# Moving the low-half split of the routed-expert gate and up weights from the vector engine to GpSimd, and rescheduling the high-half pieces on ScalarE

A Trainium2 kernel in raw Bass, reviewed for correctness before it was run.

## The reference

~~~python
import numpy as np
import jax
import jax.numpy as jnp
def _softmax(x, axis=-1):
    return jax.nn.softmax(x, axis=axis)
def _gelu(x):
    return jax.nn.gelu(x, approximate=True)
def _silu(x):
    return jax.nn.silu(x)
def _sigmoid(x):
    return jax.nn.sigmoid(x)
def _layernorm(x, axis=-1, eps=1e-05):
    m = jnp.mean(x, axis=axis, keepdims=True)
    v = jnp.var(x, axis=axis, keepdims=True)
    return (x - m) / jnp.sqrt(v + eps)
def _scatter_add(tgt, idx, src, axis=0):
    return tgt.at[idx].add(src)
def _segment_sum(src, seg, n):
    return jax.ops.segment_sum(src, seg, n)
kernel_name = 'mk_vit_tower_cls_d1_tok_img768_r4_64a31e'
def setup_inputs(seed: int=0):
    np.random.seed(seed)
    _w = jnp.asarray
    def _rec_inputs():
        import jax
        import jax.numpy as jnp
        _rk = jax.random.key(seed)
        x = 1.64766e-05 + 1.00005 * jax.random.normal(jax.random.fold_in(_rk, 1), (4, 3, 512, 192), jnp.float32)
        cls_tok = 0.02 * jax.random.normal(jax.random.fold_in(_rk, 5), (1, 1, 192), jnp.float32)
        return (x, cls_tok)
    x, cls_tok = _rec_inputs()
    def _L0_tok_setup():
        import jax, jax.numpy as jnp
        import numpy as np
        NUM_BANDS = 6
        D_MODEL = 192
        B, N = (2, 512)
        IN_FEATURES = 3 * NUM_BANDS * 2 * D_MODEL
        key = jax.random.key(seed)
        k_xyz, k_w = jax.random.split(key)
        xyz = jax.random.normal(k_xyz, (B, 3, N, D_MODEL), dtype=jnp.float32)
        freq_bands = 2.0 ** jnp.linspace(0.0, NUM_BANDS - 1, NUM_BANDS).astype(jnp.float32)
        bound = 1.0 / np.sqrt(IN_FEATURES)
        W = jax.random.uniform(k_w, (D_MODEL, IN_FEATURES), dtype=jnp.float32, minval=-bound, maxval=bound)
        return {'xyz': xyz, 'freq_bands': freq_bands, 'W': W}
    _L0_tok_all = _L0_tok_setup()
    _L0_tok_in = {k: v for k, v in _L0_tok_all.items() if k in ('freq_bands', 'W')}
    del _L0_tok_all
    def _L0_attn_setup():
        import jax, jax.numpy as jnp
        import numpy as np
        B, L, D, M = (1, 512, 192, 64)
        key = jax.random.key(seed)
        ks = jax.random.split(key, 9)
        def w(k, shape):
            return jax.random.normal(k, shape, jnp.float32) * shape[0] ** (-0.5)
        x = jax.random.normal(ks[0], (B, L, D), jnp.float32)
        Wq = w(ks[1], (D, M))
        Wk = w(ks[2], (D, M))
        Wv = w(ks[3], (D, D))
        Wf = w(ks[4], (D, M))
        bf = jnp.zeros((M,), jnp.float32)
        Wo = w(ks[5], (D, D))
        gamma = jnp.ones((D,), jnp.float32)
        beta = jnp.zeros((D,), jnp.float32)
        return {'x': x, 'Wq': Wq, 'Wk': Wk, 'Wv': Wv, 'Wf': Wf, 'bf': bf, 'Wo': Wo, 'gamma': gamma, 'beta': beta}
    _L0_attn_all = _L0_attn_setup()
    _L0_attn_in = {k: v for k, v in _L0_attn_all.items() if k in ('Wq', 'Wk', 'Wv', 'Wf', 'bf', 'Wo', 'gamma', 'beta')}
    del _L0_attn_all
    def _L0_ffn_setup():
        import jax, jax.numpy as jnp
        import numpy as np
        B, S, D = (4, 256, 192)
        E = 8
        H = 192
        HS = 768
        TOPK_ROUTED = 2
        key = jax.random.key(seed)
        ks = jax.random.split(key, 10)
        w = lambda k, shape: jax.random.normal(k, shape, dtype=jnp.float32) * 0.02
        return {'x': jax.random.normal(ks[0], (B, S, D), dtype=jnp.float32), 'router_w': w(ks[1], (D, E)), 'w_gate': w(ks[2], (E, D, H)), 'w_up': w(ks[3], (E, D, H)), 'w_down': w(ks[4], (E, H, D)), 'ws_gate': w(ks[5], (D, HS)), 'ws_up': w(ks[6], (D, HS)), 'ws_down': w(ks[7], (HS, D)), 'sg_w': w(ks[8], (D, 1)), 'sg_b': jnp.zeros((1,), jnp.float32)}
    _L0_ffn_all = _L0_ffn_setup()
    _L0_ffn_in = {k: v for k, v in _L0_ffn_all.items() if k in ('router_w', 'w_gate', 'w_up', 'w_down', 'ws_gate', 'ws_up', 'ws_down', 'sg_w', 'sg_b')}
    del _L0_ffn_all
    return {'x': x, 'cls_tok': cls_tok, 'L0_tok_freq_bands': _L0_tok_in['freq_bands'], 'L0_tok_W': _L0_tok_in['W'], 'L0_attn_Wq': _L0_attn_in['Wq'], 'L0_attn_Wk': _L0_attn_in['Wk'], 'L0_attn_Wv': _L0_attn_in['Wv'], 'L0_attn_Wf': _L0_attn_in['Wf'], 'L0_attn_bf': _L0_attn_in['bf'], 'L0_attn_Wo': _L0_attn_in['Wo'], 'L0_attn_gamma': _L0_attn_in['gamma'], 'L0_attn_beta': _L0_attn_in['beta'], 'L0_ffn_router_w': _L0_ffn_in['router_w'], 'L0_ffn_w_gate': _L0_ffn_in['w_gate'], 'L0_ffn_w_up': _L0_ffn_in['w_up'], 'L0_ffn_w_down': _L0_ffn_in['w_down'], 'L0_ffn_ws_gate': _L0_ffn_in['ws_gate'], 'L0_ffn_ws_up': _L0_ffn_in['ws_up'], 'L0_ffn_ws_down': _L0_ffn_in['ws_down'], 'L0_ffn_sg_w': _L0_ffn_in['sg_w'], 'L0_ffn_sg_b': _L0_ffn_in['sg_b']}
def reference(x, cls_tok, L0_tok_freq_bands, L0_tok_W, L0_attn_Wq, L0_attn_Wk, L0_attn_Wv, L0_attn_Wf, L0_attn_bf, L0_attn_Wo, L0_attn_gamma, L0_attn_beta, L0_ffn_router_w, L0_ffn_w_gate, L0_ffn_w_up, L0_ffn_w_down, L0_ffn_ws_gate, L0_ffn_ws_up, L0_ffn_ws_down, L0_ffn_sg_w, L0_ffn_sg_b):
    import jax
    import jax.numpy as jnp
    def _L0_tok_ref(xyz, freq_bands, W):
        import jax, jax.numpy as jnp
        import numpy as np
        NUM_BANDS = 6
        D_MODEL = 192
        B, N = (2, 512)
        IN_FEATURES = 3 * NUM_BANDS * 2 * D_MODEL
        b, c, n, d = xyz.shape
        xb = 2.0 * jnp.pi * xyz[..., None] * freq_bands
        feat = jnp.concatenate([jnp.sin(xb), jnp.cos(xb)], axis=-1)
        feat = feat.reshape(b, n, -1)
        return jnp.einsum('bnf,of->bno', feat, W)
    def _L0_attn_ref(x, Wq, Wk, Wv, Wf, bf, Wo, gamma, beta):
        import jax, jax.numpy as jnp
        import numpy as np
        B, L, D, M = (1, 512, 192, 64)
        m_dim = Wq.shape[1]
        scale = m_dim ** (-0.5)
        q = (jax.nn.elu(x @ Wq) + 1.0) * scale
        k = jax.nn.elu(x @ Wk) + 1.0
        v = x @ Wv
        forget = jax.nn.sigmoid(x @ Wf + bf)
        log_f = jnp.log(jnp.clip(forget, 1e-06, None))
        log_f_cum = jnp.clip(jnp.cumsum(log_f, axis=1), -20.0, 20.0)
        exp_neg = jnp.exp(-log_f_cum)
        exp_pos = jnp.exp(log_f_cum)
        kv = k[..., :, None] * v[..., None, :]
        cum_kv = jnp.cumsum(exp_neg[..., None] * kv, axis=1)
        Mstate = exp_pos[..., None] * cum_kv
        z = exp_pos * jnp.cumsum(exp_neg * k, axis=1)
        numerator = jnp.einsum('blm,blmd->bld', q, Mstate)
        denominator = jnp.einsum('blm,blm->bl', q, z)[..., None] + 1e-06
        h = numerator / denominator
        mu = jnp.mean(h, axis=-1, keepdims=True)
        var = jnp.var(h, axis=-1, keepdims=True)
        normed = (h - mu) / jnp.sqrt(var + 1e-05) * gamma + beta
        return normed @ Wo
    def _L0_ffn_ref(x, router_w, w_gate, w_up, w_down, ws_gate, ws_up, ws_down, sg_w, sg_b):
        import jax, jax.numpy as jnp
        import numpy as np
        B, S, D = (4, 256, 192)
        E = 8
        H = 192
        HS = 768
        TOPK_ROUTED = 2
        probs = jax.nn.softmax(x @ router_w, axis=-1)
        gates, idx = jax.lax.top_k(probs, TOPK_ROUTED)
        gates = gates / jnp.sum(gates, axis=-1, keepdims=True)
        n_exp = router_w.shape[1]
        dense_g = jnp.sum(jax.nn.one_hot(idx, n_exp, dtype=x.dtype) * gates[..., None], axis=-2)
        g = jax.nn.silu(jnp.einsum('bsd,edh->bseh', x, w_gate))
        u = jnp.einsum('bsd,edh->bseh', x, w_up)
        expert_out = jnp.einsum('bseh,ehd->bsed', g * u, w_down)
        routed = jnp.einsum('bse,bsed->bsd', dense_g, expert_out)
        shared = jax.nn.silu(x @ ws_gate) * (x @ ws_up) @ ws_down
        alpha = jax.nn.sigmoid(x @ sg_w + sg_b)
        return alpha * shared + (1.0 - alpha) * routed
    h = _L0_tok_ref(x, L0_tok_freq_bands, L0_tok_W)
    h = jnp.concatenate([jnp.broadcast_to(cls_tok, (h.shape[0], 1, h.shape[2])), h], axis=1)
    h = h + _L0_attn_ref(_layernorm(h, axis=-1), L0_attn_Wq, L0_attn_Wk, L0_attn_Wv, L0_attn_Wf, L0_attn_bf, L0_attn_Wo, L0_attn_gamma, L0_attn_beta)
    h = h + _L0_ffn_ref(_layernorm(h, axis=-1), L0_ffn_router_w, L0_ffn_w_gate, L0_ffn_w_up, L0_ffn_w_down, L0_ffn_ws_gate, L0_ffn_ws_up, L0_ffn_ws_down, L0_ffn_sg_w, L0_ffn_sg_b)
    return h
_drawn_inputs = setup_inputs
def setup_inputs(seed=0):
    import zlib
    import numpy as np
    out = dict(_drawn_inputs(seed))
    spreads = {'L0_attn_bf': (0.0, 0.546), 'L0_attn_gamma': (1.0, 0.2), 'L0_attn_beta': (0.0, 0.1)}
    factors = {'L0_attn_Wf': 3.137,
     'L0_ffn_router_w': 8.0,
     'L0_ffn_w_gate': 8.0,
     'L0_ffn_w_up': 8.0,
     'L0_ffn_w_down': 8.0,
     'L0_ffn_ws_gate': 5.451,
     'L0_ffn_ws_up': 5.468,
     'L0_ffn_ws_down': 5.351,
     'L0_ffn_sg_w': 8.0}
    for name, (base, spread) in spreads.items():
        noise = np.random.default_rng([zlib.crc32(name.encode()), seed]).standard_normal(out[name].shape)
        drawn = base * np.exp(spread * noise) if base else spread * noise
        out[name] = jnp.asarray(drawn.astype(out[name].dtype))
    for name, factor in factors.items():
        out[name] = (out[name] * factor).astype(out[name].dtype)
    return out
~~~

## The kernel before

This version passed the check below.

Parts that the change does not touch are left out, as marked.

~~~python
from contextlib import ExitStack
import numpy as np
import concourse.bass as bass
from concourse import mybir
F32 = mybir.dt.float32
F32R = mybir.dt.float32r
BF16 = mybir.dt.bfloat16
I32 = mybir.dt.int32
ALU = mybir.AluOpType
ACT = mybir.ActivationFunctionType
AX_X = mybir.AxisListType.X
P = 128
B = 4
C3 = 3
T = 512
D = 192
DB = D - P
NF = 6
M = 64
NE = 8
HS = 768
NCS = HS // P
NT = T // P
J = C3 * D
JC = J // P
NG = 2 * JC + 1
SLOTS = 3
CLS = 2
NR = NE + 2
NTOK = B * T + CLS
NBLK = B * NT + 1
NQ = B * NCS
NQB = 20
NTILE = (2 * NTOK - NE) // P + NE
XD = D + DB
ROW = XD + 2
C_DEST, C_GATE = XD, XD + 1
GROUPS = (1, 2, 4, 5, 5, 5, 7, 5, 5)
NXS = 22
NYR = 4
EP = 4
SP_ = 2
LNS = 14
TOPS = 12
GSTEPS = 3
PSTEPS = 20
RSQRT_SEED = float(0x5F3759DF)
TWO_PI = float(np.float32(2.0 * np.pi))
HALF_PI = float(np.float32(0.5 * np.pi))
LN_EPS = 1e-5
DEN_EPS = 1e-6
MAX_ODDS = float(np.float32(1e6) - np.float32(1.0))
CLIP = 20.0
FAR = 1e30
TOK = ((0, 1), (2, 3))
DN0, RT, A0, A1, A2 = 3, 4, 5, 6, 7
XT, GU, HT, YB = (5, 6), (0, 1), 7, 2
CLS_UP = (5, 6, 7)
AV_BANK, WO_BANK = (A2, A1), (A1, A0)
Q_X1, Q_QKV, Q_V23, Q_RK3, Q_SCORES, Q_AV, Q_X2, Q_WO, Q_X3, Q_LG, Q_RK = 1, 2, 3, 4, 5, 6, 8, 9, 11, 12, 14
Q_SPLIT = (7, 10, 13, 15)
PACK = {}
for name_, cols_ in (("ident", P), ("causal", P), ("qk_a", 2 * M), ("qk_b", 2 * M), ("ff_a", 2 * M), ("ff_b", 2 * M),
                     ("v_a", D), ("v_b", D), ("neg_bf", 1), ("gb_a", 2), ("gb_b", 2), ("wr", 2 * NR), ("sgb", 1),
                     ("rank", NE), ("o_a", D), ("o_b", D), ("dest", 2 * NBLK), ("iota", NTILE)):
    PACK[name_] = (sum(n for _, n in PACK.values()), cols_)
PACKED = sum(n for _, n in PACK.values())
def build(nc, xT, wT, freqs, cls_tok, packed, wsa, wsb, wds, wea, web, wdea, wdeb, blank, slots, ydram, out):
    with ExitStack() as ctx:
        def sb(name, shape, dt=F32):
            return ctx.enter_context(nc.sbuf_tensor(name, shape, dt))
        def sem(name):
            return ctx.enter_context(nc.semaphore(name))
        with ExitStack() as first:
            w_tok = first.enter_context(nc.sbuf_tensor("w_tok", [P, NG, 2 * 3, D], F32))
            feat = first.enter_context(nc.sbuf_tensor("feat", [P, SLOTS, 6, T], F32))
            x = first.enter_context(nc.sbuf_tensor("x", [P, JC + 1, T], F32))
        e_hi, e_lo, e_b = (sb(n, [P, NE, 2 * D], F32R) for n in ("e_hi", "e_lo", "e_b"))
        sr = sb("sr", [P, 2, D])
        yr = sb("yr", [P, NYR, D])
        with ExitStack() as second:
            raw_a = second.enter_context(nc.sbuf_tensor("raw_a", [P, NE, 2 * D], F32))
            raw_b = second.enter_context(nc.sbuf_tensor("raw_b", [P, NE, 2 * D], F32))
        with ExitStack() as third:
            xs = third.enter_context(nc.sbuf_tensor("xs", [P, NXS, ROW], F32))
            wd_ea = third.enter_context(nc.sbuf_tensor("wd_ea", [P, NE, D], F32))
            wd_eb = third.enter_context(nc.sbuf_tensor("wd_eb", [P, NE, D], F32))
        yin = sb("yin", [P, 2, B, NT, D])
        pad = sb("pad", [P, SLOTS * 6 * T - 2 * B * NT * D])
        s_ring = sb("s_ring", [P, 2, T])
        hid_ring = sb("hid_ring", [P, 3, T])
        pack = sb("pack", [P, PACKED])
        def part(name, lo=0, hi=P):
            c0, n = PACK[name]
            return pack[lo:hi, c0:c0 + n]
        wqk_a, wff_a, wv_a, wo_a, gb_a = (part(n) for n in ("qk_a", "ff_a", "v_a", "o_a", "gb_a"))
        wqk_b, wff_b, wv_b, wo_b = (part(n, DB, P) for n in ("qk_b", "ff_b", "v_b", "o_b"))
        gb_b, neg_bf, sgb = part("gb_b", 0, DB), part("neg_bf"), part("sgb")
        ident, causal = part("ident"), part("causal")
        rank = part("rank")
        iota = part("iota", 0, 1)
        dest = part("dest").bitcast(I32).rearrange("p (c n) -> p c n", c=2)
        wr_raw = part("wr").rearrange("p (h n) -> p h n", h=2)
        wra_hi, wra_lo, wrb = (sb(n, [P, NR], F32R) for n in ("wra_hi", "wra_lo", "wrb"))
        f_col = sb("f_col", [P, NF + 3])
        qk_scale, p_sign = sb("qk_scale", [P, 1]), sb("p_sign", [P, 1])
        half_pi, warm = sb("half_pi", [P, 1]), sb("warm", [P, 1])
# ... lines 108 to 113 left out
        H = sb("H", [P, B, NT, D])
# ... lines 115 to 119 left out
        with nc.sbuf_tensor("r", [P, 7, T], F32) as r:
# ... lines 121 to 128 left out
        with ExitStack() as fourth:
            raw_sa = fourth.enter_context(nc.sbuf_tensor("raw_sa", [P, NCS * 2 * P], F32))
            raw_sb = fourth.enter_context(nc.sbuf_tensor("raw_sb", [P, NCS * 2 * P], F32))
# ... lines 132 to 161 left out
        ps = ctx.enter_context(nc.psum_tensor("ps", [P, 8, 512], F32))
        R_E, R_PHI, R_S, R_P, R_C, R_QK, R_K = range(7)
        at = r[:, 0:4, :]
        xt_b = r[DB:P, R_K, :]
        names = """w_small f_in ws_in wds_in wde_in cls_in blank_in split_hi split_done router_split consts_ok
            n_ready r_raw r_ready sin_ready tok_group
# ... lines 168 to 173 left out
            g_psum u_psum silu_ready hid_ready down_ready out_ready
            eraw_in esplit_hi esplit_done rxt_psum rxh_ready rxl_ready rgu_psum rsilu_ready rhid_ready
            rht_psum rhtr_ready rdn_psum ry_ready hidt_zero
            gc_psum siluc_ready hidc_ready htc_psum htc_ready downc_ready sharedc_ready
            yc_in done_step final_ready finalc_ready out_dma clsout_dma"""
        S = {n: sem(n) for n in names.split()}
        (w_small, f_in, ws_in, wds_in, wde_in, cls_in, blank_in, split_hi, split_done, router_split, consts_ok,
# ... lines 181 to 187 left out
         g_psum, u_psum, silu_ready, hid_ready, down_ready, out_ready,
         eraw_in, esplit_hi, esplit_done, rxt_psum, rxh_ready, rxl_ready, rgu_psum, rsilu_ready, rhid_ready,
         rht_psum, rhtr_ready, rdn_psum, ry_ready, hidt_zero,
         gc_psum, siluc_ready, hidc_ready, htc_psum, htc_ready, downc_ready, sharedc_ready,
# ... lines 192 to 211 left out
        def choice(a):
            TP = width(a)[1]
            lo, hi = (NT, NT + 1) if a == 0 else (0, NT)
            return oh1[0:TP, lo:hi, :], oh2[0:TP, lo:hi, :]
        def alphas(a):
            TP = width(a)[1]
# ... lines 218 to 243 left out
        def _(sp):
            def load_x(b, k):
# ... lines 246 to 248 left out
                else:
                    for half in range(2):
                        sp.dma_start(x[half * DB:(half + 1) * DB, k, :], xT[b, JC * P:J, :]).then_inc(sem_, 16)
            def load_wt(k):
                if k < 2 * JC:
# ... lines 254 to 256 left out
                else:
                    for half in range(2):
                        src = wT[JC * P:J, :, :].rearrange("j (c f) o -> j c f o", f=2)[:, :, half, :]
                        sp.dma_start(w_tok[half * DB:(half + 1) * DB, k, :, :], src).then_inc(wt_in[k], 16)
            for half in range(2):
                sp.dma_start(f_col[half * DB:(half + 1) * DB, :],
                             freqs[half:half + 1, :].to_broadcast([DB, NF + 3])).then_inc(f_in, 16)
            load_x(0, 0)
            load_wt(0)
# ... lines 266 to 283 left out
            sp.wait_ge(tok_group, NG * B)
            for p in range(EP):
                cut = slice(p * NE // EP, (p + 1) * NE // EP)
                cols = slice(cut.start * 2 * D, cut.stop * 2 * D)
                sp.dma_start(raw_a[:, cut, :].rearrange("p e n -> p (e n)"), wea[:, cols]).then_inc(eraw_in, 16)
                sp.dma_start(raw_b[:, cut, :].rearrange("p e n -> p (e n)"), web[:, cols]).then_inc(eraw_in, 16)
            sp.wait_ge(esplit_done, EP)
            sp.dma_start(wd_ea[:, :, :].rearrange("p e d -> p (e d)"), wdea).then_inc(wde_in, 16)
            sp.dma_start(wd_eb[:, :, :].rearrange("p e d -> p (e d)"), wdeb).then_inc(wde_in, 16)
# ... lines 293 to 319 left out
                sp.dma_start(out[b, 0:1, :], h_c[0:1, 0, :]).then_inc(clsout_dma, 16)
            store(B - 1)
            sp.wait_ge(out_dma, 16 * B)
            sp.wait_ge(clsout_dma, 16 * B)
        @block.gpsimd
        def _(pool):
            def rounds(a, k):
                q = NG * a + k
                if not (q < SLOTS):
                    pool.wait_ge(tok_group, q - SLOTS + 1)
                if a == 0 and k == 0:
                    pool.wait_ge(f_in, 32)
                pool.wait_ge(xc_in[x_block(k)], x_parts(k) * (a + 1))
                for i in range(3):
                    fi = f_index(k, i)
                    ins = pool.tensor_scalar(feat[:, k % SLOTS, i, :].bitcast(I32), x[:, x_block(k), :],
                                             f_col[:, fi:fi + 1], 1.0, ALU.mult, ALU.mult)
                ins.then_inc(n_ready, 1)
            def second_payload(a):
                pool.wait_ge(xn2_ready, a + 1)
                if a >= 2:
                    pool.wait_ge(scat, scattered(a - 1))
                for a_ in ((0, 1) if a == 1 else (a,)):
                    TP, nt = width(a_)[1:]
                    b0 = NBLK - 1 if a_ == 0 else (a_ - 1) * NT
                    one_, two_ = payload(a_), payload(a_, 1)
                    pool.tensor_copy(two_[:, :, 0:XD], one_[:, :, 0:XD])
                    for c, p_ in enumerate((one_, two_)):
                        ins = pool.tensor_copy(p_[:, :, C_DEST].bitcast(I32), dest[0:TP, c, b0:b0 + nt])
                ins.then_inc(payb_ready, 1)
            def scatter(a, t):
                if t == 0:
                    pool.wait_ge(blank_in, 16)
                    pool.wait_ge(payb_ready, a)
                    pool.wait_ge(gates_ready, a + 1)
                    pool.wait_ge(slots_ready, a)
                TP = CLS if t == NT else P
                for c in range(2):
                    idx = posi[0:TP, a % 2, t, c:c + 1]
                    pool.indirect_dma_start(slots, bass.IndirectOffsetOnAxis(ap=idx, axis=0),
                                            (pay_a[a % 2], pay_b)[c][0:TP, t, :], None).then_inc(scat, 16)
            def y_scatter(s):
                pool.wait_ge(ry_ready, s + 1)
                idx = xs[:, s % NXS, C_DEST:C_DEST + 1].bitcast(I32)
                pool.indirect_dma_start(ydram, bass.IndirectOffsetOnAxis(ap=idx, axis=0),
                                        yr[:, s % NYR, :], None).then_inc(yscat[s % NYR], 16)
            for b in range(B):
                for k in range(NG):
                    rounds(b, k)
                    if b >= 2:
                        if k == 1:
                            second_payload(b - 1)
                        for t in {6: (0,), 7: (1, 2), 8: (3, 4)}.get(k, ()):
                            if t < ranked(b - 1):
                                scatter(b - 1, t)
            second_payload(B - 1)
            for t in range(ranked(B - 1)):
                scatter(B - 1, t)
            second_payload(B)
            for t in range(ranked(B)):
                scatter(B, t)
            for s in range(NTILE):
                y_scatter(s)
        @block.scalar
        def _(act):
            def sines(a, k, halves=(0, 1)):
                q = NG * a + k
                if 0 in halves:
                    act.wait_ge(r_ready, q + 1)
                    act.activation(feat[:, k % SLOTS, 0:3, :], feat[:, k % SLOTS, 0:3, :], ACT.Sin,
                                   scale=TWO_PI).then_inc(sin_ready, 1)
                if 1 in halves:
                    act.activation(feat[:, k % SLOTS, 3:6, :], feat[:, k % SLOTS, 3:6, :], ACT.Sin,
                                   bias=half_pi[:, :], scale=-TWO_PI).then_inc(sin_ready, 1)
            def take_h(b):
                act.wait_ge(tok_group, NG * (b + 1))
                if b == 0:
                    act.wait_ge(split_done, SP_)
                for i in range(2):
                    ins = act.activation(H[:, b, 2 * i:2 * i + 2, :].rearrange("p a b -> p (a b)"),
                                         ps[:, TOK[b % 2][i], 0:2 * D], ACT.Copy)
                ins.then_inc(h_ready, 1)
            def attn1(a):
                W, TP, nt = width(a)
                act.wait_ge(xpose1, a + 1)
                act.activation(xt_a[:, 0:W], ps[:, A0, 0:W], ACT.Copy).then_inc(xta_ready, 1)
            def take_v(a, i):
                W, TP, nt = width(a)
                if i == 0:
                    act.wait_ge(v01_psum, a + 1)
                else:
                    act.wait_ge(v23_psum, a)
                n = min(2, nt)
                ins = act.activation(v[0:TP, 2 * i:2 * i + n, 0:D],
                                     ps[0:TP, (A1, A0)[i], 0:n * D].rearrange("p (t d) -> p t d", d=D), ACT.Copy)
                if nt == 1 or i == 1:
                    ins.then_inc(v_ready, 1)
            def odds(a):
                W, TP, nt = width(a)
                act.wait_ge(f_psum, a + 1)
                act.activation(r[:, R_S, 0:W], ps[:, A0, 0:W], ACT.Exp, bias=neg_bf[:, :],
                               scale=-1.0).then_inc(odds_ready, 1)
                act.wait_ge(e_ready, a + 1)
                act.activation(r[:, R_E, 0:W], r[:, R_E, 0:W], ACT.Exp).then_inc(ee_ready, 1)
            def log_odds(a):
# ... lines 425 to 477 left out
            def split_hi_piece(p):
                act.wait_ge(ws_in, 32)
                n = NCS * 2 * P // SP_
                cut, cols = slice(p * NCS // SP_, (p + 1) * NCS // SP_), slice(p * n, (p + 1) * n)
                act.activation(wa_hi[:, cut, :, :].rearrange("p c t n -> p (c t n)"), raw_sa[:, cols], ACT.Copy)
                act.activation(wb[:, cut, :, :].rearrange("p c t n -> p (c t n)"), raw_sb[:, cols],
                               ACT.Copy).then_inc(split_hi, 1)
            def expert_hi(p):
                act.wait_ge(eraw_in, 32 * EP)
                cut = slice(p * NE // EP, (p + 1) * NE // EP)
                act.activation(e_hi[:, cut, :].rearrange("p e n -> p (e n)"),
                               raw_a[:, cut, :].rearrange("p e n -> p (e n)"), ACT.Copy)
                act.activation(e_b[:, cut, :].rearrange("p e n -> p (e n)"),
                               raw_b[:, cut, :].rearrange("p e n -> p (e n)"), ACT.Copy).then_inc(esplit_hi, 1)
            def tile_high(s):
                act.wait_ge(rxt_psum, s + 1)
# ... lines 494 to 558 left out
            for q in range(NQB):
# ... lines 560 to 580 left out
                if q == Q_RK:
                    take_ranks(B)
                if q in Q_SPLIT:
                    expert_hi(Q_SPLIT.index(q))
            for i in range(NTILE + 2):
                if i < NTILE:
# ... lines 587 to 597 left out
        def _(dve):
            def layernorm(src, dst, a, which, TP, nt, done, twice=False, parts=(0, 1, 2)):
# ... lines 600 to 621 left out
                if 2 in parts:
                    for i in range(nt):
                        ins = dve.tensor_scalar(dst[0:TP, i, 0:D], src[0:TP, i, 0:D], mv[0:TP, i, 0:1],
                                                y[0:TP, i:i + 1], ALU.subtract, ALU.mult)
                        if twice:
                            ins = dve.tensor_scalar(dst[0:TP, i, D:XD], src[0:TP, i, P:D], mv[0:TP, i, 0:1],
                                                    y[0:TP, i:i + 1], ALU.subtract, ALU.mult)
                    ins.then_inc(done, 1)
            def remainders(a, k):
# ... lines 631 to 633 left out
                for i in range(3):
                    fi = f_index(k, i)
                    ins = dve.scalar_tensor_tensor(feat[:, s, i, :], x[:, x_block(k), :], f_col[:, fi:fi + 1],
                                                   feat[:, s, i, :].bitcast(I32), ALU.mult, ALU.subtract)
                ins.then_inc(r_raw, 1)
                dve.wait_ge(r_raw, q + 1)
# ... lines 640 to 648 left out
            def attn1(a):
                W, TP, nt = width(a)
                dve.wait_ge(xpose1, a + 1)
                dve.tensor_copy(xt_b[:, 0:W], ps[0:DB, A1, 0:W]).then_inc(xtb_ready, 1)
            def negatives(a):
                W, TP, nt = width(a)
# ... lines 655 to 719 left out
            def attn6(a):
                W, TP, nt = width(a)
                dve.wait_ge(xpose2, a + 1)
                dve.tensor_scalar(xt_b[:, 0:W], ps[0:DB, A2, 0:W], gb_b[:, 0:1], gb_b[:, 1:2], ALU.mult,
                                  ALU.add).then_inc(ntb_ready, 1)
            def attn7(a, parts=(0, 1, 2)):
# ... lines 726 to 741 left out
            def attn8(a):
                W, TP, nt = width(a)
                xh_a_, xl_a_, xh_b_, xl_b_ = operands(a)
                dve.wait_ge(xh_ready, a + 1)
                dve.tensor_tensor(xl_a_, ps[:, A2, 0:W], xh_a_.bitcast(F32), ALU.subtract)
                dve.tensor_tensor(xl_b_, ps[:, A1, 0:W], xh_b_.bitcast(F32), ALU.subtract).then_inc(xl_ready, 1)
            def router(a):
                W, TP, nt = width(a)
# ... lines 750 to 770 left out
                assert step[0] == TOPS
                dve.tensor_tensor(dz[0:TP, 0:nt, 0], top[0:TP, 2, 0:nt], top[0:TP, 0, 0:nt], ALU.subtract)
                dve.tensor_scalar(dz[0:TP, 0:nt, 1], lg[0:TP, 0:nt, NE], sgb[0:TP, 0:1], -1.0, ALU.add,
                                  ALU.mult).then_inc(dz_ready, 1)
# ... lines 775 to 797 left out
            def places(a, parts=(0, 1, 2)):
# ... lines 799 to 807 left out
                if 0 in parts:
# ... lines 809 to 812 left out
                    next_(dve.tensor_copy(nba[:, :], nbi[:, :]))
                    next_(dve.tensor_tensor(new[:, :], nba[:, :], nbk[:, :], ALU.subtract))
                    next_(dve.tensor_tensor_scan(incl[:, :], one[:, 0:1].to_broadcast([P, NE]), new[:, :],
                                                 nxt[:, 0:1], ALU.mult, ALU.add))
                    next_(dve.tensor_tensor(excl[:, :], incl[:, :], new[:, :], ALU.subtract))
                    dve.scalar_tensor_tensor(th[:, :], nbk[:, :], float(P), cnt[:, :], ALU.mult, ALU.subtract)
                    dve.scalar_tensor_tensor(base[:, :], cnt[:, :], -1.0, dold[:, :], ALU.add, ALU.add)
                    next_(dve.tensor_tensor(gap[:, :], excl[:, :], nbk[:, :], ALU.subtract))
                    next_(dve.scalar_tensor_tensor(dd[:, :], gap[:, :], float(P), dold[:, :], ALU.mult, ALU.subtract))
                if 1 in parts:
                    dve.tensor_tensor(slot_, rk, wide(base[:, :]), ALU.add)
                    next_(dve.tensor_tensor(past_, rk, wide(th[:, :]), ALU.is_gt))
                    next_(dve.tensor_tensor(past_, past_, wide(dd[:, :]), ALU.mult))
                    next_(dve.tensor_tensor(slot_, slot_, past_, ALU.add))
                    dve.tensor_tensor(sl1[:, 0:n, :], slot_, oh1[:, 0:n, :], ALU.mult)
                    next_(dve.tensor_tensor(sl2[:, 0:n, :], slot_, oh2[:, 0:n, :], ALU.mult))
                    dve.tensor_reduce(posf[:, 0:n, 0], sl1[:, 0:n, :], AX_X, ALU.add)
                    next_(dve.tensor_reduce(posf[:, 0:n, 1], sl2[:, 0:n, :], AX_X, ALU.add))
                    if a >= 3:
                        dve.wait_ge(scat, scattered(a - 2))
                    ins = dve.tensor_copy(posi[:, a % 2, 0:n, :], posf[:, 0:n, :])
                    ins.then_inc(slots_ready, 1)
                    next_(dve.tensor_copy(cnt[:, :], aft[:, :]))
                if 2 in parts:
                    wide_t = iota.unsqueeze(2).to_broadcast([1, NTILE, NE - 1])
                    firsts = excl[0:1, 1:NE].unsqueeze(1).to_broadcast([1, NTILE, NE - 1])
                    dve.tensor_copy(nbk[:, :], nba[:, :])
                    dve.tensor_copy(nxt[:, :], incl[:, NE - 1:NE])
                    dve.tensor_scalar(em_w[:, :], iota, incl[0:1, NE - 1:NE], -float(NE - 1), ALU.is_ge, ALU.mult)
                    dve.tensor_tensor(em_z[:, :, :], wide_t, firsts, ALU.is_ge)
                    next_(dve.scalar_tensor_tensor(grow[:, :], new[:, :], 0.0, dd[:, :], ALU.is_gt, ALU.mult))
                    next_(dve.tensor_tensor(dold[:, :], dold[:, :], grow[:, :], ALU.add))
                    next_(dve.tensor_reduce(em_r[:, :], em_z[:, :, :], AX_X, ALU.add))
                    next_(dve.tensor_tensor(emap[:, :], emap[:, :], em_w[:, :], ALU.add))
                    next_(dve.tensor_tensor(emap[:, :], emap[:, :], em_r[:, :], ALU.add))
                    if a == B:
                        dve.tensor_copy(emapi[:, :], emap[:, :]).then_inc(emap_ready, 1)
            def hidden(q):
                dve.wait_ge(u_psum, q + 1)
                dve.wait_ge(silu_ready, q + 1)
                if q >= 3:
                    dve.wait_ge(down_ready, q - 2)
                dve.tensor_tensor(hid_ring[:, q % 3, :], s_ring[:, q % 2, :], ps[:, shared_bank(q, 1), :],
                                  ALU.mult).then_inc(hid_ready, 1)
            def finish(f):
                dve.wait_ge(down_ready, NCS * (f + 1))
                for t in range(NT):
                    h_ = H[:, f, t, :]
                    ins = dve.scalar_tensor_tensor(h_, ps[:, DN0 + t // 2, (t % 2) * D:(t % 2 + 1) * D],
                                                   alpha[:, f * NT + t:f * NT + t + 1], h_, ALU.mult, ALU.add)
                ins.then_inc(out_ready, 1)
            def split_piece(p):
                n = NCS * 2 * P // SP_
                cut, cols = slice(p * NCS // SP_, (p + 1) * NCS // SP_), slice(p * n, (p + 1) * n)
                dve.wait_ge(split_hi, p + 1)
                dve.tensor_tensor(wa_lo[:, cut, :, :].rearrange("p c t n -> p (c t n)"), raw_sa[:, cols],
                                  wa_hi[:, cut, :, :].rearrange("p c t n -> p (c t n)").bitcast(F32), ALU.subtract)
                low = wb[DB:P, cut, :, :].rearrange("p c t n -> p (c t n)")
                dve.tensor_tensor(low, raw_sb[DB:P, cols], low.bitcast(F32), ALU.subtract).then_inc(split_done, 1)
            def expert_lo(p):
                cut = slice(p * NE // EP, (p + 1) * NE // EP)
                dve.wait_ge(esplit_hi, p + 1)
                dve.tensor_tensor(e_lo[:, cut, :].rearrange("p e n -> p (e n)"),
                                  raw_a[:, cut, :].rearrange("p e n -> p (e n)"),
                                  e_hi[:, cut, :].rearrange("p e n -> p (e n)").bitcast(F32), ALU.subtract)
                low = e_b[DB:P, cut, :].rearrange("p e n -> p (e n)")
                dve.tensor_tensor(low, raw_b[DB:P, cut, :].rearrange("p e n -> p (e n)"), low.bitcast(F32),
                                  ALU.subtract).then_inc(esplit_done, 1)
            def tile_low(s):
                dve.wait_ge(rxh_ready, s + 1)
                if s >= 2:
                    dve.wait_ge(rgu_psum, s - 1)
                dve.tensor_tensor(xlr[:, s % 2, :], ps[:, XT[s % 2], 0:2 * P], xhr[:, s % 2, :].bitcast(F32),
                                  ALU.subtract).then_inc(rxl_ready, 1)
            def tile_hidden(s):
                dve.wait_ge(rsilu_ready, s + 1)
                if s >= 2:
                    dve.wait_ge(rht_psum, s - 1)
                dve.tensor_tensor(hidt[:, s % 2, 0:D], sr[:, s % 2, :], ps[:, GU[s % 2], D:2 * D],
                                  ALU.mult).then_inc(rhid_ready, 1)
            def tile_out(s):
                dve.wait_ge(rdn_psum, s + 1)
                if s >= NYR:
                    dve.wait_ge(yscat[s % NYR], 16 * (s // NYR))
                dve.tensor_scalar(yr[:, s % NYR, :], ps[:, YB, 0:D], xs[:, s % NXS, C_GATE:C_GATE + 1], None,
                                  ALU.mult).then_inc(ry_ready, 1)
            def cls_hidden(n):
                dve.wait_ge(siluc_ready, n + 1)
                u = ps[0:CLS, CLS_UP[n], :].rearrange("p (j h m) -> p j h m", j=2, h=2)
                dve.tensor_tensor(hid_cls[:, n, :, :], s_cls[:, n, :, :], u[:, :, 1, :], ALU.mult).then_inc(hidc_ready, 1)
            def cls_hidden_t():
                dve.wait_ge(htc_psum, 1)
                dve.tensor_copy(ht_cls[:, :], ps[:, CLS_UP[0], 0:NCS * CLS]).then_inc(htc_ready, 1)
            def cls_shared():
                dve.wait_ge(downc_ready, 1)
                dve.scalar_tensor_tensor(h_c[:, 0, :], ps[0:CLS, CLS_UP[1], 0:D], alphas(0)[:, 0:1], h_c[:, 0, :],
                                         ALU.mult, ALU.add).then_inc(sharedc_ready, 1)
                dve.wait_ge(sharedc_ready, 1)
            def flat(t):
                return t.rearrange("p i d -> p (i d)")
            def combine(b):
                dve.wait_ge(y_in[b], 32)
                if b < B - 1:
                    dve.wait_ge(out_ready, b + 1)
                h_ = flat(H[:, b, :, :])
                dve.tensor_tensor(h_, h_, flat(yin[:, 0, b, :, :]), ALU.add).then_inc(done_step, 1)
                dve.wait_ge(done_step, b + 1)
                ins = dve.tensor_tensor(h_, h_, flat(yin[:, 1, b, :, :]), ALU.add)
                if b < B - 1:
                    ins.then_inc(final_ready, 1)
                else:
                    ins.then_inc(done_step, 1)
                    dve.wait_ge(done_step, b + 2)
            def cls_combine():
# ... lines 927 to 953 left out
            dve.wait_ge(router_split, 1)
            dve.tensor_tensor(wra_lo[:, :], wr_raw[:, 0, :], wra_hi[:, :].bitcast(F32), ALU.subtract)
            dve.tensor_tensor(wrb[DB:P, :], wr_raw[DB:P, 1, :], wrb[DB:P, :].bitcast(F32),
                              ALU.subtract).then_inc(router_split, 1)
            remainders(0, 3)
            attn2(0)
# ... lines 960 to 997 left out
                remainders(b, 6)
                attn5(b)
                remainders(b, 7)
                attn6(b)
                if b >= 2:
                    places(b - 1, [2])
                remainders(b, 8)
                attn7(b)
                if b + 1 < B:
                    remainders(b + 1, 0)
                attn8(b)
            attn0(B)
            router(B - 1)
            for q in range(NQB):
                hidden(q)
                if q == 0:
                    gates(B - 1)
                if q == Q_X1:
                    attn1(B)
                if q == Q_QKV:
                    negatives(B)
                    clip_odds(B)
                if q == Q_V23:
                    running_sum(B)
                    weigh_qk(B)
                if q == Q_RK3:
                    places(B - 1, [0, 1])
                if q == Q_SCORES:
                    attn3(B)
                    places(B - 1, [2])
                if q == Q_AV:
                    attn5(B)
                if q == Q_X2:
                    attn6(B)
                if q == Q_WO:
                    attn7(B)
                if q == Q_X3:
                    attn8(B)
                if q == Q_LG:
                    router(B)
                    gates(B)
                if q == Q_RK:
                    places(B, [0, 1])
                    places(B, [2])
                if q >= 1 and q % NCS == 0:
                    finish(q // NCS - 1)
                if q in Q_SPLIT:
                    expert_lo(Q_SPLIT.index(q))
            dve.memset(hidt[:, :, D:2 * P], 0.0).then_inc(hidt_zero, 1)
            for i in range(NTILE + 3):
                if i < NTILE:
                    tile_low(i)
                if 1 <= i < NTILE + 1:
                    tile_hidden(i - 1)
                if i >= 3:
                    tile_out(i - 3)
            hidden(NQB)
            for n in range(3):
                cls_hidden(n)
            hidden(NQB + 1)
            cls_hidden_t()
            combine(0)
            hidden(NQB + 2)
            cls_shared()
            combine(1)
            hidden(NQB + 3)
            combine(2)
            cls_combine()
            combine(3)
            dve.wait_ge(down_ready, NQ)
            for t in range(NT):
                h_ = H[:, B - 1, t, :]
                ins = dve.scalar_tensor_tensor(h_, ps[:, DN0 + t // 2, (t % 2) * D:(t % 2 + 1) * D],
                                               alpha[:, (B - 1) * NT + t:(B - 1) * NT + t + 1], h_, ALU.mult, ALU.add)
            ins.then_inc(final_ready, 1)
        @block.tensor
        def _(pe):
            def project(a, k):
                q = NG * a + k
                if a == 0:
                    pe.wait_ge(wt_in[k], x_parts(k))
                elif a >= 2 and k == 0:
                    pe.wait_ge(h_ready, a - 1)
                for i in range(6):
                    if i % 3 == 0:
                        pe.wait_ge(sin_ready, 2 * q + 1 + i // 3)
                    for t in range(NT):
                        ins = pe.matmul(ps[:, TOK[a % 2][t // 2], (t % 2) * D:(t % 2 + 1) * D],
                                        feat[:, k % SLOTS, i, t * P:(t + 1) * P], w_tok[:, k, i, :],
                                        start=(k == 0 and i == 0 and t % 2 == 0), stop=(k == NG - 1 and i == 5),
                                        skip_group_check=True)
                ins.then_inc(tok_group, 1)
            def attn1(a):
                W, TP, nt = width(a)
# ... lines 1092 to 1095 left out
                for i in range(nt):
                    ins = pe.transpose(ps[0:DB, A1, i * P:i * P + TP], xn_[0:TP, i, P:D], ident[0:TP, 0:TP])
                ins.then_inc(xpose1, 1)
            def values(a, first):
# ... lines 1100 to 1154 left out
            def attn6(a):
# ... lines 1156 to 1160 left out
                for i in range(nt):
                    ins = pe.transpose(ps[0:DB, A2, i * P:i * P + TP], xn_[0:TP, i, P:D], ident[0:TP, 0:TP])
                ins.then_inc(xpose2, 1)
            def attn7(a):
# ... lines 1165 to 1185 left out
            def router(a):
# ... lines 1187 to 1192 left out
                for i in range(nt):
                    o, c = ps[0:TP, logit_bank(a), 16 * i:16 * i + NR], slice(i * P, i * P + TP)
                    pe.matmul(o, xh_a_[:, c], wra_hi[:, :], start=True, stop=False)
                    pe.matmul(o, xh_a_[:, c], wra_lo[:, :], start=False, stop=False)
# ... lines 1197 to 1263 left out
            def tile_up(s, e):
# ... lines 1265 to 1269 left out
                if s == 0:
                    pe.wait_ge(esplit_done, EP)
                if s >= 2:
                    pe.wait_ge(rhid_ready, s - 1)
                xh, xl = xhr[:, s % 2, :], xlr[:, s % 2, :]
                pe.matmul(o, xh[:, 0:P], of(e_hi), start=True, stop=False)
                pe.matmul(o, xh[:, 0:P], of(e_lo), start=False, stop=False)
                pe.matmul(o, xl[:, 0:P], of(e_hi), start=False, stop=False)
                pe.matmul(o, xh[:, P:2 * P], of(e_b), start=False, stop=False)
                pe.matmul(o, xl[:, P:2 * P], of(e_b), start=False, stop=True).then_inc(rgu_psum, 1)
            def tile_hidden_t(s):
                pe.wait_ge(rhid_ready, s + 1)
# ... lines 1282 to 1419 left out
def kernel(x, cls_tok, L0_tok_freq_bands, L0_tok_W, L0_attn_Wq, L0_attn_Wk, L0_attn_Wv, L0_attn_Wf, L0_attn_bf,
# ... lines 1421 to 1432 left out
    ff = np.tile(np.asarray(L0_attn_Wf), (1, 2))
    for name, w in (("qk", qk), ("ff", ff), ("v", np.asarray(L0_attn_Wv)), ("o", np.asarray(L0_attn_Wo))):
        put(name + "_a", w[0:P])
        put(name + "_b", w[P:D], DB)
    put("neg_bf", np.tile(np.asarray(L0_attn_bf), 2).reshape(P, 1))
    gb = np.stack([np.asarray(L0_attn_gamma), np.asarray(L0_attn_beta)], axis=1)
# ... lines 1439 to 1457 left out
    wd_ = np.asarray(L0_ffn_w_down).transpose(1, 0, 2)
    wde[:, 0], wde[0:DB, 1] = wd_[0:P], wd_[P:D]
    fr = np.asarray(L0_tok_freq_bands)
    arrays = {
# ... lines 1462 to 1477 left out
    args = [nc.dram_tensor(f"in_{n}", a.shape, mybir.dt.from_np(a.dtype), kind="ExternalInput").ap()
            for n, a in arrays.items()]
    slots = nc.dram_tensor("slots", (NTILE * P, ROW), F32, kind="Internal").ap()
    ydram = nc.dram_tensor("ydram", (2 * NTOK + NTILE * P, D), F32, kind="Internal").ap()
    out = nc.dram_tensor("out", (B, T + 1, D), F32, kind="ExternalOutput").ap()
# ... lines 1483 to 1486 left out
~~~

## The change

The expert gate and up weights are split into a rounded float32r high part and a float32r remainder so that the routed matmuls keep near-fp32 accuracy. The change takes the remainder subtractions off the vector engine, which is busy during the shared-expert loop, and gives them to GpSimd, which is idle between the scatter of block `B - 1` and the payload of block `B`. ScalarE produces the high parts earlier, at steps 5, 7, 9 and 11, so that the last block's scatter is not held back for long.

~~~diff
--- before.py
+++ after.py
@@ -57,9 +57,9 @@
 XT, GU, HT, YB = (5, 6), (0, 1), 7, 2
 CLS_UP = (5, 6, 7)
 AV_BANK, WO_BANK = (A2, A1), (A1, A0)
 Q_X1, Q_QKV, Q_V23, Q_RK3, Q_SCORES, Q_AV, Q_X2, Q_WO, Q_X3, Q_LG, Q_RK = 1, 2, 3, 4, 5, 6, 8, 9, 11, 12, 14
-Q_SPLIT = (7, 10, 13, 15)
+Q_SPLIT = (5, 7, 9, 11)
 PACK = {}
 for name_, cols_ in (("ident", P), ("causal", P), ("qk_a", 2 * M), ("qk_b", 2 * M), ("ff_a", 2 * M), ("ff_b", 2 * M),
                      ("v_a", D), ("v_b", D), ("neg_bf", 1), ("gb_a", 2), ("gb_b", 2), ("wr", 2 * NR), ("sgb", 1),
                      ("rank", NE), ("o_a", D), ("o_b", D), ("dest", 2 * NBLK), ("iota", NTILE)):
@@ -362,8 +362,17 @@
                 pool.wait_ge(ry_ready, s + 1)
                 idx = xs[:, s % NXS, C_DEST:C_DEST + 1].bitcast(I32)
                 pool.indirect_dma_start(ydram, bass.IndirectOffsetOnAxis(ap=idx, axis=0),
                                         yr[:, s % NYR, :], None).then_inc(yscat[s % NYR], 16)
+            def expert_lo(p):
+                cut = slice(p * NE // EP, (p + 1) * NE // EP)
+                pool.wait_ge(esplit_hi, p + 1)
+                pool.tensor_tensor(e_lo[:, cut, :].rearrange("p e n -> p (e n)"),
+                                  raw_a[:, cut, :].rearrange("p e n -> p (e n)"),
+                                  e_hi[:, cut, :].rearrange("p e n -> p (e n)").bitcast(F32), ALU.subtract)
+                low = e_b[DB:P, cut, :].rearrange("p e n -> p (e n)")
+                pool.tensor_tensor(low, raw_b[DB:P, cut, :].rearrange("p e n -> p (e n)"), low.bitcast(F32),
+                                  ALU.subtract).then_inc(esplit_done, 1)
             for b in range(B):
                 for k in range(NG):
                     rounds(b, k)
                     if b >= 2:
@@ -374,8 +383,10 @@
                                 scatter(b - 1, t)
             second_payload(B - 1)
             for t in range(ranked(B - 1)):
                 scatter(B - 1, t)
+            for p in range(EP):
+                expert_lo(p)
             second_payload(B)
             for t in range(ranked(B)):
                 scatter(B, t)
             for s in range(NTILE):
@@ -868,17 +879,8 @@
                 dve.tensor_tensor(wa_lo[:, cut, :, :].rearrange("p c t n -> p (c t n)"), raw_sa[:, cols],
                                   wa_hi[:, cut, :, :].rearrange("p c t n -> p (c t n)").bitcast(F32), ALU.subtract)
                 low = wb[DB:P, cut, :, :].rearrange("p c t n -> p (c t n)")
                 dve.tensor_tensor(low, raw_sb[DB:P, cols], low.bitcast(F32), ALU.subtract).then_inc(split_done, 1)
-            def expert_lo(p):
-                cut = slice(p * NE // EP, (p + 1) * NE // EP)
-                dve.wait_ge(esplit_hi, p + 1)
-                dve.tensor_tensor(e_lo[:, cut, :].rearrange("p e n -> p (e n)"),
-                                  raw_a[:, cut, :].rearrange("p e n -> p (e n)"),
-                                  e_hi[:, cut, :].rearrange("p e n -> p (e n)").bitcast(F32), ALU.subtract)
-                low = e_b[DB:P, cut, :].rearrange("p e n -> p (e n)")
-                dve.tensor_tensor(low, raw_b[DB:P, cut, :].rearrange("p e n -> p (e n)"), low.bitcast(F32),
-                                  ALU.subtract).then_inc(esplit_done, 1)
             def tile_low(s):
                 dve.wait_ge(rxh_ready, s + 1)
                 if s >= 2:
                     dve.wait_ge(rgu_psum, s - 1)
@@ -1040,10 +1042,8 @@
                     places(B, [0, 1])
                     places(B, [2])
                 if q >= 1 and q % NCS == 0:
                     finish(q // NCS - 1)
-                if q in Q_SPLIT:
-                    expert_lo(Q_SPLIT.index(q))
             dve.memset(hidt[:, :, D:2 * P], 0.0).then_inc(hidt_zero, 1)
             for i in range(NTILE + 3):
                 if i < NTILE:
                     tile_low(i)
~~~

## The check

The check is the build for the chip, then a run in the instruction-level simulator with its race detector on. The run must end, and the outputs must be finite and agree with the reference within bounds. The ways it can end:

A. it passes
B. a data race: two accesses to the same memory (SBUF, PSUM or DRAM) that nothing orders, a PSUM bank conflict among them
C. a semaphore race: a wait that different increments can meet, or an increment or clear that is not ordered with a wait and can change what the wait sees
D. deadlock or hang: instructions wait on each other for ever, whether the build finds the cycle, the simulator stops, or the run times out
E. NaN or inf turns up in an output or on the way
F. wrong values: finite, but they differ from the reference by more than the check allows
G. a read of memory that was never written or still holds another tile's data, or an access out of bounds
H. the build refuses the kernel: no space, an operand or instruction that the hardware rules do not allow, or a check of the builder such as low-precision accumulation
I. the chip stops the program with an error

## The review, before the run

**Overlaid SBUF.** By size, `e_hi`, `e_lo`, `e_b`, `sr` and `yr` (9216 + 384 + 768 = 10368 words) cover `w_tok` exactly. `raw_a` and `raw_b` (6144 words) lie over `feat`, and so do `xs` and `wd_ea`/`wd_eb` (8748 words).
- GpSimd must not write `e_lo` before PE has finished with `w_tok`. The chain is `sp.wait_ge(tok_group, NG * B)`, the weight DMAs, `act.wait_ge(eraw_in, 32 * EP)`, `esplit_hi`, then `pool.wait_ge(esplit_hi, p + 1)`. The vector engine relied on the same chain.
- GpSimd's own `feat` writes in `rounds` are consumed before the last `tok_group`, so the raw load is ordered after them.
- The end of `raw_b` is overwritten by the `wd_ea` load, which SP issues only after `sp.wait_ge(esplit_done, EP)`. The `xs` loads are not shown, but they need the later scatters as well.
- The ACT reads of `raw_a` precede `esplit_hi`, so `esplit_done` covers them too.

**Semaphore counts.** `esplit_hi` gets 4 increments, all from ACT, and GpSimd waits for 1 to 4. `esplit_done` gets 4, now all from GpSimd, and SP and PE wait for 4. No second producer remains, because the DVE function and its call are both deleted.

**Unsignalled first subtraction.** Only the `e_b` operation of each piece carries `then_inc`. `rounds` already signals three GpSimd operations through the last one, so this in-order completion is already relied on. Each core finishes its share of the first operation before the second.

The two operations write different tensors and neither reads the other's output. No GpSimd-to-GpSimd read-after-write arises.

**Deadlock, the main risk.** GpSimd now blocks between `scatter(B - 1, t)` and `second_payload(B)` until ACT finishes step 11.
- To get there it needs `slots_ready` ≥ 3 from `places(B - 1, [0, 1])` at DVE step 4, and `gates_ready` ≥ 4 from step 0. Neither needs the expert split.
- ACT steps 5 to 11 need PE, DVE and the raw DMAs. SP issues those DMAs after `tok_group` reaches 36, before the shared loop matters.
- Signals GpSimd gives after the block are `payb_ready` for `B`, `scat` for `B`, and `yscat`. `places(B)` waits only for `scattered(a - 2)`, which is block 2, already issued.
- `gates(B)` runs at DVE step 12. Even if its hidden lines waited for the last payload, ACT's step 11 lies before it.
- PE needs `esplit_done` at `tile_up(0)`. The vector engine's routed tiles follow its shared loop, so no cycle closes.

**Ordering that DVE loses.** DVE no longer waits for `esplit_hi`. `hidden(q)` still waits `silu_ready` for q + 1 at every step, which ties DVE to ACT's progress. No shown DVE operation touches the raw buffers now. `tile_out` gets `xs` and `yr` ordering from `rdn_psum` and `yscat`.

**Coverage and numerics.** Each `cut` takes two experts, and four pieces cover all eight. PE never reads an unwritten `e_lo`. The arithmetic is the same: fp32 inputs, subtract, float32r output. The in-place `low` maps each element onto itself.

**Build.** All operands are in SBUF, so GpSimd's lack of a PSUM port does not matter. Both inputs of the second operation start at partition 64. The Trainium skill's page "GPSIMD Engine Reference" names `TENSOR_TENSOR` as an engine operation, roughly half the vector engine's speed. That costs time only.

The place that deserves the least trust is the float32r output of `pool.tensor_tensor`. The shown kernel has no GpSimd compute instruction writing that dtype before, so a dtype rule could object. Nothing in the notes forbids it. The hidden waits in `gates` and in the SP tail come second.

Chances: A 86%, B 4%, C 1%, D 3%, E 0.5%, F 1%, G 0.5%, H 3.5%, I 0.5%.

Forecast: A

## The result

The version failed with a data race.

~~~text
RaceCondition: Serialization hazard (Pool instruction with Q7 core 4 reading SBUF partitions 64-79 then Pool instruction with Q7 core 0 reading SBUF partitions 64-79): the earlier instruction is Pool instruction #152 and engine Pool is only synchronized with Pool instructions through #143 when the current instruction issues; two Q7 cores both reading, or both writing, the same 16 SBUF partitions at the same time can corrupt data and hang the Pool engine (seen on trn2 hardware). Make the Pool engine wait for the earlier instruction's completion before it issues the current one.
Earlier instruction:
I-460 :  PL TensorTensor wait:S[esplit_hi]>=1 out=[dt.float32r@e_lo_set:[[3072, 128], [1, 768]]] in=[dt.float32@raw_a_set:[[3072, 128], [1, 768]], dt.float32@e_hi_set:[[3072, 128], [1, 768]]] op=AluOpType.subtract 
Current instruction:
I-461 :  PL TensorTensor out=[dt.float32r@e_b_set+196608:[[3072, 64], [1, 768]]] in=[dt.float32@raw_b_set+196608:[[3072, 64], [1, 768]], dt.float32@e_b_set+196608:[[3072, 64], [1, 768]]] op=AluOpType.subtract  update:S[esplit_done]++1
~~~

## The repair

A later version passed the same check. Against the failing version:

~~~diff
--- before.py
+++ after.py
@@ -281,19 +281,19 @@
             sp.dma_start(w_down[:, :, :].rearrange("p c d -> p (c d)"), wds).then_inc(wds_in, 16)
             next_x(1)
             next_x(2)
             sp.wait_ge(tok_group, NG * B)
             for p in range(EP):
                 cut = slice(p * NE // EP, (p + 1) * NE // EP)
                 cols = slice(cut.start * 2 * D, cut.stop * 2 * D)
                 sp.dma_start(raw_a[:, cut, :].rearrange("p e n -> p (e n)"), wea[:, cols]).then_inc(eraw_in, 16)
                 sp.dma_start(raw_b[:, cut, :].rearrange("p e n -> p (e n)"), web[:, cols]).then_inc(eraw_in, 16)
-            sp.wait_ge(esplit_done, EP)
+            sp.wait_ge(esplit_done, 2 * EP)
             sp.dma_start(wd_ea[:, :, :].rearrange("p e d -> p (e d)"), wdea).then_inc(wde_in, 16)
             sp.dma_start(wd_eb[:, :, :].rearrange("p e d -> p (e d)"), wdeb).then_inc(wde_in, 16)
             sp.wait_ge(scat, scattered(B))
             s = 0
             for g, n in enumerate(GROUPS):
                 if s >= NXS:
                     last = s + n - 1 - NXS
                     for i in range(NYR):
                         sp.wait_ge(yscat[i], 16 * (last // NYR + 1))
@@ -361,23 +361,21 @@
             def y_scatter(s):
                 pool.wait_ge(ry_ready, s + 1)
                 idx = xs[:, s % NXS, C_DEST:C_DEST + 1].bitcast(I32)
                 pool.indirect_dma_start(ydram, bass.IndirectOffsetOnAxis(ap=idx, axis=0),
                                         yr[:, s % NYR, :], None).then_inc(yscat[s % NYR], 16)
             def expert_lo(p):
                 cut = slice(p * NE // EP, (p + 1) * NE // EP)
                 pool.wait_ge(esplit_hi, p + 1)
                 pool.tensor_tensor(e_lo[:, cut, :].rearrange("p e n -> p (e n)"),
-                                  raw_a[:, cut, :].rearrange("p e n -> p (e n)"),
-                                  e_hi[:, cut, :].rearrange("p e n -> p (e n)").bitcast(F32), ALU.subtract)
-                low = e_b[DB:P, cut, :].rearrange("p e n -> p (e n)")
-                pool.tensor_tensor(low, raw_b[DB:P, cut, :].rearrange("p e n -> p (e n)"), low.bitcast(F32),
-                                  ALU.subtract).then_inc(esplit_done, 1)
+                                   raw_a[:, cut, :].rearrange("p e n -> p (e n)"),
+                                   e_hi[:, cut, :].rearrange("p e n -> p (e n)").bitcast(F32),
+                                   ALU.subtract).then_inc(esplit_done, 1)
             for b in range(B):
                 for k in range(NG):
                     rounds(b, k)
                     if b >= 2:
                         if k == 1:
                             second_payload(b - 1)
                         for t in {6: (0,), 7: (1, 2), 8: (3, 4)}.get(k, ()):
                             if t < ranked(b - 1):
                                 scatter(b - 1, t)
@@ -874,18 +872,24 @@
                 ins.then_inc(out_ready, 1)
             def split_piece(p):
                 n = NCS * 2 * P // SP_
                 cut, cols = slice(p * NCS // SP_, (p + 1) * NCS // SP_), slice(p * n, (p + 1) * n)
                 dve.wait_ge(split_hi, p + 1)
                 dve.tensor_tensor(wa_lo[:, cut, :, :].rearrange("p c t n -> p (c t n)"), raw_sa[:, cols],
                                   wa_hi[:, cut, :, :].rearrange("p c t n -> p (c t n)").bitcast(F32), ALU.subtract)
                 low = wb[DB:P, cut, :, :].rearrange("p c t n -> p (c t n)")
                 dve.tensor_tensor(low, raw_sb[DB:P, cols], low.bitcast(F32), ALU.subtract).then_inc(split_done, 1)
+            def expert_lo(p):
+                cut = slice(p * NE // EP, (p + 1) * NE // EP)
+                dve.wait_ge(esplit_hi, p + 1)
+                low = e_b[DB:P, cut, :].rearrange("p e n -> p (e n)")
+                dve.tensor_tensor(low, raw_b[DB:P, cut, :].rearrange("p e n -> p (e n)"), low.bitcast(F32),
+                                  ALU.subtract).then_inc(esplit_done, 1)
             def tile_low(s):
                 dve.wait_ge(rxh_ready, s + 1)
                 if s >= 2:
                     dve.wait_ge(rgu_psum, s - 1)
                 dve.tensor_tensor(xlr[:, s % 2, :], ps[:, XT[s % 2], 0:2 * P], xhr[:, s % 2, :].bitcast(F32),
                                   ALU.subtract).then_inc(rxl_ready, 1)
             def tile_hidden(s):
                 dve.wait_ge(rsilu_ready, s + 1)
                 if s >= 2:
@@ -1037,18 +1041,20 @@
                     attn8(B)
                 if q == Q_LG:
                     router(B)
                     gates(B)
                 if q == Q_RK:
                     places(B, [0, 1])
                     places(B, [2])
                 if q >= 1 and q % NCS == 0:
                     finish(q // NCS - 1)
+                if q in Q_SPLIT:
+                    expert_lo(Q_SPLIT.index(q))
             dve.memset(hidt[:, :, D:2 * P], 0.0).then_inc(hidt_zero, 1)
             for i in range(NTILE + 3):
                 if i < NTILE:
                     tile_low(i)
                 if 1 <= i < NTILE + 1:
                     tile_hidden(i - 1)
                 if i >= 3:
                     tile_out(i - 3)
             hidden(NQB)
@@ -1262,19 +1268,19 @@
                 pe.transpose(ps[:, XT[s % 2], 0:P], xs[:, s % NXS, 0:P], ident)
                 pe.transpose(ps[:, XT[s % 2], P:2 * P], xs[:, s % NXS, P:XD], ident).then_inc(rxt_psum, 1)
             def tile_up(s, e):
                 o = ps[:, GU[s % 2], 0:2 * D]
                 def of(w):
                     return w[:, bass.ds(e, 1), :].rearrange("p e n -> p (e n)")
                 pe.wait_ge(rxh_ready, s + 1)
                 pe.wait_ge(rxl_ready, s + 1)
                 if s == 0:
-                    pe.wait_ge(esplit_done, EP)
+                    pe.wait_ge(esplit_done, 2 * EP)
                 if s >= 2:
                     pe.wait_ge(rhid_ready, s - 1)
                 xh, xl = xhr[:, s % 2, :], xlr[:, s % 2, :]
                 pe.matmul(o, xh[:, 0:P], of(e_hi), start=True, stop=False)
                 pe.matmul(o, xh[:, 0:P], of(e_lo), start=False, stop=False)
                 pe.matmul(o, xl[:, 0:P], of(e_hi), start=False, stop=False)
                 pe.matmul(o, xh[:, P:2 * P], of(e_b), start=False, stop=False)
                 pe.matmul(o, xl[:, P:2 * P], of(e_b), start=False, stop=True).then_inc(rgu_psum, 1)
             def tile_hidden_t(s):
~~~

## Which parts matter

Each of these was run through the same check:

- the repair without its part at lines 1271 to 1271 (from `pe.wait_ge(esplit_done, EP)`) of the failing version: passed the check
- only the part of the repair at lines 370 to 374 (from `raw_a[:, cut, :].rearrange("p e n -> p (e n)"),`) of the failing version: gave wrong values ("output 0 (4, 513, 192): relative error 5.365e-01 (under 2e-2 is asked for); farthest at (1, 9, 38): 53.443294525146484 for 22.89041519165039")
- the repair without its part at lines 290 to 290 (from `sp.wait_ge(esplit_done, EP)`) of the failing version: failed with a semaphore race ("SemaphoreRace: Pool (I-464) increments semaphore 178:esplit_done from 4 to 5 and is not ordered after SP (I-119)'s wait for it >= 4, which can be met by DVE (I-2667) (incremented it to 4) and also by this update: on hardware the wait may pass after either.")
- the repair without its part at lines 1046 to 1046 (from `dve.memset(hidt[:, :, D:2 * P], 0.0).then_inc(hidt_zero, 1)`) of the failing version: deadlocked ("DeadlockException: Deadlock detected! / simulate(): machine quiescent with 15 timeline(s) still parked — deadlock: /   core 0 I-1000: parked on SemWait { wait: SyncWait { sync_type: semaphore, id: 179, ant_name: Some("rxt_psum"), wait_mode: sem_ge_imm, wait_value: Some(1), wait_reg: None }, receive_overhead_ns: 8 }")
- only the part of the repair at lines 290 to 290 (from `sp.wait_ge(esplit_done, EP)`) of the failing version: failed with a data race, as before
- only the part of the repair at lines 883 to 883 (from `def tile_low(s):`) of the failing version: failed with a data race, as before

## Why

**The fault.** `expert_lo(p)` now issues two GpSimd subtractions back to back with different start partitions. The first covers partitions 0 to 127 (`e_lo[:, cut, :]`, `raw_a`, `e_hi`). The second covers partitions 64 to 127 (`low = e_b[DB:P, cut, :]`, `raw_b[DB:P, cut, :]`). Nothing stands between them, and only the second has `.then_inc(esplit_done, 1)`.

The message fits this numerically. A row is `NE * 2 * D` = 3072 elements, so the offset 196608 is 64 rows: partition 64. The pattern `[1, 768]` is two experts of 384. `esplit_hi` >= 1 and `e_lo` at offset 0 make this the first piece, p = 0.

In I-460 core 4 serves partitions 64-79. In I-461, by the message, core 0 serves the same 16, so the share is counted from the operand's first partition. Each core starts its share of I-461 when it has finished its own share of I-460. Core 0 may then read partitions 64-79 while core 4 still reads them for I-460.

I-460 prints no `update`, so no semaphore wait placed before I-461 can cover it. Pool's known synchronisation stops at #143, and I-460 is #152. Both instructions also write there, to `e_lo` and `e_b`.

By the same reading the next piece's full-width operation follows the half-width one unordered, since `pool.wait_ge(esplit_hi, p + 1)` waits on ACT. That pair was not reported.

The old DVE code had the same two shapes, and the hazard is one of Q7 cores. The other GpSimd compute shown starts at partition 0 in `rounds` and, where its operands are printed, in `second_payload`.

**The repair.** The part at 370 to 374 removes the hazard. It takes the half-width subtraction off GpSimd, so `expert_lo` there issues only full-width instructions and each core keeps its own partitions. That removes the cause; it does not hide it from the checker. Run alone, this part gave no race but wrong values (5.365e-01), because partitions 64 to 127 of `e_b` kept the rounded weight instead of the remainder.

The DVE function (883) and its call (1046) restore that subtraction. The function's part alone left the race. The repair without the call deadlocked. In code order SP stands at `sp.wait_ge(esplit_done, 2 * EP)`, ahead of the `GROUPS` loop. GpSimd can give only 4 increments, and the other 4 were to come from the missing DVE call. The printed waiter on `rxt_psum` is probably downstream: the transposes read `xs`, whose loads appear to sit behind SP's wait.

The SP wait of `2 * EP` is needed because two engines now give 8 increments. Without it the run ended in a semaphore race: Pool's update from 4 to 5 can also meet SP's wait for 4. Alone, it left the data race.

The PE wait at 1271 is not needed for the check; the repair passed without it. By the code, `tile_up(0)` also waits `rxh_ready`, which appears to follow from `xs` loads behind SP's wait for 8.

`Q_SPLIT = (5, 7, 9, 11)` is kept by the repair, so it is not the fault. The re-indentation does nothing.

**Unsettled.** Signalling every GpSimd subtraction and waiting on GpSimd before the next is what the message asks for; not run. The evidence does not say which wait gave the bound #143.

## On a chip

Probably yes: the tool message says that two Q7 cores reading, or both writing, the same 16 partitions at once can corrupt data and hang the Pool engine, "seen on trn2 hardware". The Trainium skill's GPSIMD page supports the missing order, since consecutive Pool instructions do not hold the cores together. The read-against-read harm rests on the message alone, and no chip run is shown.

## The review in hindsight

The review passed the right place. It wrote "Each core finishes its share of the first operation before the second" and concluded "No GpSimd-to-GpSimd read-after-write arises." Both sentences can hold and the race still stands. Unchecked was that a core's share means the same partitions in both instructions, and that only a dependence through data matters.

It also leaned on `rounds`, which "already signals three GpSimd operations through the last one". Those three all cover the full 128 partitions, so the comparison does not reach a pair with different starts.

The fact was in hand: "Both inputs of the second operation start at partition 64" was noted, but only as a build question. Setting `e_lo[:, cut, :]` beside `e_b[DB:P, cut, :]` shows a full-width instruction followed by one starting at partition 64, with no increment on the first. The skill's warning that Pool instructions are no barrier between cores made that pair worth a suspicion. Taken literally, the page's core-to-partition map would keep core 4 on partitions 64-79, so the counting from the start partition comes from the message. The distrust went instead to the float32r output, which neither the failing run nor the repaired one objected to. The deadlock and count work was not contradicted.

## What to carry to other kernels

When work moves from VectorE to GpSimd, list the start partition and partition count of each Pool instruction and of the earlier Pool instructions whose completion it has not waited for. If the starts differ and the ranges overlap, different Q7 cores can serve the same 16 partitions, and even two reads need a wait on the earlier instruction's completion. An unsignalled instruction gives the next one no semaphore increment to wait on. When a second engine joins a semaphore, recount every wait on it, since increments from either engine can meet an intermediate value: here SP's wait left at 4 of 8 became a semaphore race.
